# A change to a kernel

A Trainium2 kernel in raw Bass. Each change is traced through the code before it is run; then its result is given, and at the end why.

## The inputs

From the reference program:

~~~python
kernel_name = 'mk_xattn_seq_d1_seqx_r2_432b35'
~~~

The reference program's inputs, by name, type and shape:

~~~text
x: float32 [16, 256, 512]
ctx_1024: float32 [16, 256, 512]
fside_BxSx2_0: float32 [16, 256, 2]
fside_BxS2x2_0: float32 [16, 256, 2]
mask_BxS2_bf1: bool [16, 256]
L0_xattn_q_norm_g: float32 [512]
L0_xattn_q_norm_b: float32 [512]
L0_xattn_kv_norm_g: float32 [512]
L0_xattn_kv_norm_b: float32 [512]
L0_xattn_in_proj_w: float32 [1536, 512]
L0_xattn_in_proj_b: float32 [1536]
L0_xattn_out_proj_w: float32 [512, 512]
L0_xattn_out_proj_b: float32 [512]
L0_xattn_spatial_scale: float32 [16]
L0_xattn_spatial_offset: float32 [16]
L0_xattn_mlp_norm_g: float32 [512]
L0_xattn_mlp_norm_b: float32 [512]
L0_xattn_mlp_w1: float32 [2048, 512]
L0_xattn_mlp_b1: float32 [2048]
L0_xattn_mlp_w2: float32 [512, 2048]
L0_xattn_mlp_b2: float32 [512]
~~~

## The kernel

This version passes the check below. Parts that the changes do not touch are left out, as marked.

~~~python
from contextlib import ExitStack
import concourse.bass as bass
from concourse import mybir
F32 = mybir.dt.float32
F32R = mybir.dt.float32r
BF16 = mybir.dt.bfloat16
F16 = mybir.dt.float16
U8 = mybir.dt.uint8
ALU = mybir.AluOpType
ACT = mybir.ActivationFunctionType
P = 128
LN_EPS = 1e-05
P_SCALE = 2.0 ** 14
HI, LO = 0, 1
PASSES = ((HI, HI), (HI, LO), (LO, HI))
PV_PASSES = ((0, 0), (0, 1), (0, 2), (1, 0), (1, 1))
class Signal:
    def __init__(self, sem, step=1):
        self.sem, self.step, self.count = sem, step, 0
class Queue:
    def __init__(self):
        self.ops, self.seen = [], {}
    def wait(self, *marks):
        for mark in marks:
            if mark is None:
                continue
            signal, value = mark
            if self.seen.get(id(signal), 0) < value:
                self.seen[id(signal)] = value
                self.ops.append(lambda e, s=signal.sem, v=value: e.wait_ge(s, v))
    def do(self, make, signal=None):
        if signal is None:
            self.ops.append(make)
            return None
        signal.count += signal.step
        self.ops.append(lambda e, s=signal: make(e).then_inc(s.sem, s.step))
        return signal, signal.count
    def run(self, engine):
        for op in self.ops:
            op(engine)
def build_block(nc, x, ctx, tok_xy, q_xy, mask, w_qkv, w_o, w_1, w_2, cols, b_o, b_2, sp_scale, sp_offset, out, x1_dram):
    B, L, D = x.shape
    T = ctx.shape[1]
    H = sp_scale.shape[1]
    HD = D // H
    FF = w_1.shape[1]
    KT = D // P
    LC, TC = L // P, T // P
    HG, HPG = H // 4, 4
    MT = FF // P
    N_ITEMS = B * H
    GROUP_TOK = 512
    N_GROUPS = B * L // GROUP_TOK
    GT = GROUP_TOK // P
    SCORE_SCALE = float(HD) ** -0.5
    assert (L, T, D, HD, KT, HG) == (256, 256, 512, 32, 4, 4)
    es = ExitStack()
    with es:
        ARENA, ARENA_END = 16512, 229344
        at, top = {}, [ARENA]
        def sb(name, shape, dt, off=None):
            size = mybir.dt.size(dt)
            for n in shape[1:]:
                size *= n
            if off is None:
                off = top[0]
                top[0] += (size + 31) // 32 * 32
                assert top[0] <= ARENA_END, (name, top[0])
            at[name] = off
            return nc.alloc_sbuf_tensor_at(name, shape, dt, offset=off)
        ident = sb("ident", [P, P], F32)
        cols_sb = sb("cols", [P, cols.shape[1]], F32)
        scale_neg = sb("scale_neg", [P, H], F32)
        offset_sb = sb("offset", [P, H], F32)
        q_neg = sb("q_neg", [P, B * LC * 2], F32)
        gq = sb("gq", [P, KT], F32)
        bias_qkv = sb("bias_qkv", [P, 12], F32)
# ... lines 78 to 82 left out
        b_o_sb = sb("b_o", [P, D], F32)
        SOFT_RING, PT_RING, STACK_RING = 7, 6, 3
# ... lines 85 to 88 left out
        w_qkv_sb = sb("w_qkv_sb", [P, 2, KT, 3 * D], F32R)
        xT = sb("xT", [P, 2, 2, 2, KT, L], F32R)
        raw = sb("raw", [P, 4, D], F32)
        tok_rows = sb("tok_rows", [P, 2, T], F32)
        sq = sb("sq", [P, LC, T], F32)
        stack = sb("stack", [P, STACK_RING, HPG, 2, L], F32R)
        qk_parts = sb("qk_parts", [P, 3, 2, L], F32R)
        v_rest = sb("v_rest", [P, D], F32)
        soft = sb("soft", [P, SOFT_RING, LC, T], F32)
        pT = sb("pT", [P, PT_RING, 2, TC * L], F16)
        v_parts = sb("v_parts", [P, 2, TC, 3, D], BF16)
        dist = sb("dist", [P, 2, LC, T], F32)
        attnT = sb("attnT", [P, 2, 2, HG, L], F32R)
        w_o_sb = sb("w_o_sb", [P, 2, KT, D], F32R)
        mask_u8 = sb("mask_u8", [P, T], U8)
        mask_row = sb("mask_row", [P, 2, T], F32)
        CHUNKS, CHUNK = MT // 4, 4
        chunk_bytes = 2 * KT * CHUNK * P * 4
        w_1_sb = [sb(f"w_1_{c}", [P, 2, KT, CHUNK * P], F32R, at["w_qkv_sb"] + c * chunk_bytes) for c in range(CHUNKS)]
        w_2_at = (at["stack"] + chunk_bytes // 2, at["soft"], at["soft"] + chunk_bytes, at["w_o_sb"])
# ... lines 109 to 113 left out
        x1_g = [sb(f"x1_g{g}", [P, GT, D], F32, off) for g, off in enumerate((at["raw"], at["soft"] + 2 * chunk_bytes))]
# ... lines 115 to 122 left out
        def bank(name):
            return es.enter_context(nc.psum_tensor(name, [P, 512], F32))
        ps_s = [bank("ps_s0"), bank("ps_s1")]
        ps_pt = [bank("ps_pt0"), bank("ps_pt1")]
        ps_pv = bank("ps_pv")
        ps_tr = bank("ps_tr")
        ps_qk = bank("ps_qk")
        ps_vo = bank("ps_vo")
        def sig(name, step=1):
            return Signal(es.enter_context(nc.semaphore(name)), step)
        def dsig(name):
            return sig(name, 16)
        pe, act, dve, pool, sp = Queue(), Queue(), Queue(), Queue(), Queue()
        s_cols, s_small, s_bo = dsig("s_cols"), dsig("s_small"), dsig("s_bo")
        cols_in = sp.do(lambda e: e.dma_start(cols_sb[:], cols), s_cols)
        small_in = None
        for dst, src in ((scale_neg[:], sp_scale.to_broadcast([P, H])), (offset_sb[:], sp_offset.to_broadcast([P, H])),
                         (q_neg[:], q_xy)):
            small_in = sp.do(lambda e, d=dst, s=src: e.dma_start(d, s), s_small)
        bo_in = sp.do(lambda e: e.dma_start(b_o_sb[:], b_o.to_broadcast([P, D])), s_bo)
        G_Q, B_Q, G_KV, B_KV, B_IN, G_M, B_M, B_1 = 0, 4, 8, 12, 16, 28, 32, 36
        s_id, s_cst = sig("s_id"), sig("s_cst")
        pool.wait(pool.do(lambda e: e.memset(ident[:], 0.0), s_id))
        ident_done = pool.do(lambda e: e.affine_select(out=ident[:], in_=ident[:], compare_op=ALU.not_equal, fill=1.0,
                                                       base=0, pattern=[[-1, P]], channel_multiplier=1), s_id)
        pool.wait(ident_done)
        ones_done = pool.do(lambda e: e.memset(stack[96:97, :, :, 0, :].bitcast(F32), 1.0), s_id)
        pool.wait(ones_done)
        half_done = pool.do(lambda e: e.memset(neg_half[:], -0.5), s_id)
        dve.wait(cols_in, small_in)
        dve.do(lambda e: e.tensor_scalar(scale_neg[:], scale_neg[:], -1.0, None, ALU.mult), s_cst)
        gq_done = dve.do(lambda e: e.tensor_scalar(gq[:], cols_sb[:, G_Q:G_Q + KT], SCORE_SCALE, None, ALU.mult), s_cst)
        consts_done = dve.do(lambda e: e.tensor_scalar(q_neg[:], q_neg[:], -1.0, None, ALU.mult), s_cst)
        s_w = [dsig("s_w0"), dsig("s_w1")]
        s_w_hi, s_w_lo, s_bmm, s_bcol = sig("s_w_hi"), sig("s_w_lo"), sig("s_bmm"), sig("s_bcol")
        stages = (raw[:], soft[:, 0:4, :, :].rearrange("p a b c -> p a (b c)"))
        w_lo_done = {}
        bmm_done = None
        def weight_parts(sec, k):
            if sec < 3:
                return [w_qkv_sb[:, part, k, sec * D:(sec + 1) * D] for part in (HI, LO)]
            return [w_o_sb[:, part, k, :] for part in (HI, LO)]
        for sec in range(4):
            stage = stages[sec % 2]
            src = w_o if sec == 3 else w_qkv[:, sec * D:(sec + 1) * D]
            sp.wait(w_lo_done.get(sec - 2), bmm_done if sec >= 2 else None)
            w_in = sp.do(lambda e, d=stage, s=src.rearrange("(k p) n -> p k n", p=P): e.dma_start(d, s), s_w[sec % 2])
            if sec < 3:
                b_ln = B_Q if sec == 0 else B_KV
                pe.wait(w_in, cols_in)
                for m in range(KT):
                    for k in range(KT):
                        mm = lambda e, m=m, k=k, sec=sec, st=stage, b=b_ln: e.matmul(
                            ps_tr[:, sec * KT + m:sec * KT + m + 1], st[:, k, m * P:(m + 1) * P],
                            cols_sb[:, b + k:b + k + 1], start=(k == 0), stop=(k == KT - 1))
                        last = pe.do(mm, s_bmm if (m, k) == (KT - 1, KT - 1) else None)
                bmm_done = last
            act.wait(w_in, gq_done)
            dve.wait(w_in)
            for k in range(KT):
                hi, lo = weight_parts(sec, k)
                g = {0: gq[:, k:k + 1], 3: 1.0}.get(sec, cols_sb[:, G_KV + k:G_KV + k + 1])
                hi_done = act.do(lambda e, o=hi, i=stage[:, k, :], g=g: e.activation(o, i, ACT.Copy, scale=g), s_w_hi)
                dve.wait(hi_done, gq_done)
                w_lo_done[sec] = dve.do(lambda e, o=lo, i=stage[:, k, :], g=g, h=hi: e.scalar_tensor_tensor(
                    out=o, in0=i, scalar=g, in1=h.bitcast(F32), op0=ALU.mult, op1=ALU.subtract), s_w_lo)
        stage_free = (w_lo_done[3], w_lo_done[2], bmm_done)
        dve.wait(bmm_done)
        dve.wait(dve.do(lambda e: e.tensor_tensor(bias_qkv[:], ps_tr[:, 0:12], cols_sb[:, B_IN:B_IN + 12], ALU.add), s_bcol))
        bcol_done = dve.do(lambda e: e.tensor_scalar(bias_qkv[:, 0:KT], bias_qkv[:, 0:KT], SCORE_SCALE, None, ALU.mult), s_bcol)
        s_raw = [dsig(f"s_raw{i}") for i in range(4)]
        s_st, s_ag, s_ve, s_rs, s_ap = sig("s_st"), sig("s_ag"), sig("s_ve"), sig("s_rs"), sig("s_ap")
        s_xtr, s_xhi, s_xlo = sig("s_xtr"), sig("s_xhi"), sig("s_xlo")
# ... lines 196 to 198 left out
        s_xy, s_sq, s_d2, s_dist = dsig("s_xy"), sig("s_sq"), sig("s_d2"), sig("s_dist")
# ... lines 200 to 204 left out
        done = {}
        FIRST_USE = ("xlo_last", "qklo_last", "vo_free", "vc_last", "x1st_last", "gy_last")
        def got(*key):
            if key not in done and (key[0] in FIRST_USE or any(i < 0 for i in key[1:])):
                return None
            return done[key]
        CTX, X = 1, 0
        x_rows = x.rearrange("b (c p) d -> (b c) p d", p=P)
        c_rows = ctx.rearrange("b (c p) d -> (b c) p d", p=P)
        def load_tile(b, i):
            src = (x_rows if i < 2 else c_rows)[b * 2 + i % 2]
            sp.wait(got("xtr", b - 1, i), *(stage_free if b == 0 else ()))
            done["raw", b, i] = sp.do(lambda e: e.dma_start(raw[:, i, :], src), s_raw[i])
        def load_geometry(b):
            sp.wait(got("sq", b - 1))
            done["xy", b] = sp.do(lambda e, b=b: e.dma_start(
                tok_rows[:], tok_xy[b:b + 1].to_broadcast([P, 2, T])), s_xy)
            sp.wait(got("mrow_conv", b - 1))
            done["mask", b] = sp.do(lambda e, b=b: e.dma_start(mask_u8[96:97, :], mask[b:b + 1, :]), s_mu)
        def norm_stats(b, i):
            dve.wait(got("raw", b, i), got("ap", b - 1, i), got("rstd", b - 1, i // 2))
            st = dve.do(lambda e: e.bn_stats(stats[:, i, :], raw[:, i, :]), s_st)
            dve.wait(st)
            done["ag", b, i] = dve.do(lambda e: e.bn_aggr(mean_var[:, i, :], stats[:, i, :]), s_ag)
        def norm_eps(b, which):
            pair = slice(2 * which, 2 * which + 2)
            dve.wait(got("ag", b, 2 * which + 1), got("rstd", b - 1, which))
            done["ve", b, which] = dve.do(lambda e: e.tensor_scalar(
                var_eps[:, pair], mean_var[:, pair, 1], LN_EPS, None, ALU.add), s_ve)
        def norm_rstd(b, which):
            pair = slice(2 * which, 2 * which + 2)
            pool.wait(got("ve", b, which), half_done, got("ap", b - 1, 2 * which + 1))
            done["rstd", b, which] = pool.do(lambda e: e.tensor_tensor(rstd[:, pair], var_eps[:, pair], neg_half[:, pair], ALU.pow), s_rs)
        def norm_apply(b, i):
            dve.wait(got("rstd", b, i // 2))
            done["ap", b, i] = dve.do(lambda e: e.tensor_scalar(
                raw[:, i, :], raw[:, i, :], mean_var[:, i, 0:1], rstd[:, i:i + 1], ALU.subtract, ALU.mult), s_ap)
        def x_transpose(b, i):
            pe.wait(got("ap", b, i), got("xlo_last"), ident_done, bcol_done)
            for k in range(KT):
                tr = lambda e, i=i, k=k: e.transpose(ps_tr[:, k * P:(k + 1) * P], raw[:, i, k * P:(k + 1) * P], ident[:])
                last = pe.do(tr, s_xtr if k == KT - 1 else None)
            done["xtr", b, i] = last
# ... lines 248 to 255 left out
            done["xlo", b, i] = done["xlo_last",] = dve.do(lambda e, o=lo, s=src, h=hi: e.tensor_tensor(
                o, s, h.bitcast(F32), ALU.subtract), s_xlo)
        def qk_steps(G, which):
            b, hg = divmod(G, HG)
            ring = b % 2
            steps = []
            for k in range(KT):
                for wp, xp in PASSES:
                    first, last = (k, wp, xp) == (0, 0, 0), (k, wp, xp) == (KT - 1,) + PASSES[-1]
                    col = which * D + hg * P
                    mm = lambda e, k=k, wp=wp, xp=xp, f=first, l=last, c=col: e.matmul(
                        ps_qk[:, which * L:(which + 1) * L], w_qkv_sb[:, wp, k, c:c + P], xT[:, ring, which, xp, k, :], start=f, stop=l)
                    def step(mm=mm, f=first, l=last):
                        if f:
                            pe.wait(got("xlo", b, 2 * which + 1), got("qklo_last"), w_lo_done[1])
                        r = pe.do(mm, s_qk if l else None)
                        if l:
                            done["qk", G, which] = r
                    steps.append(step)
            return steps
        def qk_split(G):
# ... lines 277 to 280 left out
                his = slice(0, 2) if which else slice(1, 3)
                hi_of.append(qk_parts[:, his, which, :])
                lo_of.append(qk_parts[:, 2 if which else 0, which, :])
            act.wait(got("qk", G, 1), got("stack", G - 1), bcol_done)
            for which in range(2):
                twice = src[which].rearrange("p (o l) -> p o l", o=1).to_broadcast([P, 2, L])
                hi_done = act.do(lambda e, o=hi_of[which], i=twice, c=col[which]: e.activation(o, i, ACT.Identity, bias=c), s_qkhi)
            dve.wait(hi_done)
            for which in range(2):
                done["qklo", G] = done["qklo_last",] = dve.do(
# ... lines 291 to 302 left out
        def mask_steps(b):
            row, src = mask_row[96:97, b % 2, :], mask_u8[96:97, :]
            dve.wait(got("mask", b), got("stack", 4 * (b - 1) - 1))
            m1 = dve.do(lambda e: e.tensor_scalar(row, src, 0.0, -3.0e38, ALU.is_equal, ALU.mult), s_mrow)
            done["mrow_conv", b] = m1
            dve.wait(m1)
            done["mrow", b] = dve.do(lambda e: e.tensor_scalar(row, row, 3.0e38, None, ALU.mult), s_mrow)
        def v_steps(b, tt):
            ring = b % 2
            steps = []
            for k in range(KT):
                for xp, wp in PASSES:
                    first, last = (k, xp, wp) == (0, 0, 0), (k, xp, wp) == (KT - 1,) + PASSES[-1]
                    mm = lambda e, k=k, wp=wp, xp=xp, f=first, l=last: e.matmul(
                        ps_vo[:], xT[:, ring, 1, xp, k, tt * P:(tt + 1) * P], w_qkv_sb[:, wp, k, 2 * D:3 * D], start=f, stop=l)
                    def step(mm=mm, f=first, l=last):
                        if f:
                            pe.wait(got("xlo", b, 3), got("vo_free"), w_lo_done[2])
                        r = pe.do(mm, s_v if l else None)
                        if l:
                            done["vproj", b, tt] = r
                    steps.append(step)
            return steps
        def v_split(b, tt):
            first = v_parts[:, b % 2, tt, 0, :]
            act.wait(got("vproj", b, tt), got("pv", 4 * (b - 2) + 3))
            va = act.do(lambda e: e.activation(first, ps_vo[:], ACT.Copy), s_va)
            dve.wait(va, got("vc_last"))
            done["vr", b, tt] = done["vo_free",] = dve.do(lambda e: e.tensor_tensor(v_rest[:], ps_vo[:], first, ALU.subtract), s_vr)
        def v_second(b, tt):
            act.wait(got("vr", b, tt))
            done["vb", b, tt] = act.do(lambda e: e.activation(v_parts[:, b % 2, tt, 1, :], v_rest[:], ACT.Copy), s_vb)
        def v_third(b, tt):
            pool.wait(got("vb", b, tt))
            done["v", b, tt] = done["vc_last",] = pool.do(lambda e: e.tensor_tensor(
                v_parts[:, b % 2, tt, 2, :], v_rest[:], v_parts[:, b % 2, tt, 1, :], ALU.subtract), s_vc)
        def dist_square(b, c):
            act.wait(got("xy", b), consts_done, got("d2", b - 1), got("bias", H * (b - 1) - 1))
            for lc in range(LC):
                dst = (dist[:, b % 2, lc, :], sq[:, lc, :])[c]
                col = (b * LC + lc) * 2 + c
                done["sq", b] = act.do(lambda e, o=dst, q=col: e.activation(o, tok_rows[:, c, :], ACT.Square, bias=q_neg[:, q:q + 1]), s_sq)
        def dist_sum(b):
            dve.wait(got("sq", b))
            d = dist[:, b % 2, :, :]
            done["d2", b] = dve.do(lambda e: e.tensor_tensor(d, d, sq[:], ALU.add), s_d2)
        def dist_floor(b):
            dve.wait(got("d2", b))
            d = dist[:, b % 2, :, :]
            done["d2max", b] = dve.do(lambda e: e.tensor_scalar(d, d, 0.0, None, ALU.max), s_d2)
        def dist_sqrt(b):
            d = dist[:, b % 2, :, :]
            act.wait(got("d2max", b))
            done["dist", b] = act.do(lambda e: e.activation(d, d, ACT.Sqrt), s_dist)
        def bias_tile(i):
            b, h = divmod(i, H)
            pool.wait(got("dist", b), got("t", i - SOFT_RING), consts_done, *(stage_free if i < SOFT_RING else ()))
            done["bias", i] = pool.do(lambda e: e.tensor_scalar(
                soft[:, i % SOFT_RING, :, :], dist[:, b % 2, :, :], scale_neg[:, h:h + 1], offset_sb[:, h:h + 1], ALU.mult, ALU.add), s_bias)
        def scores(i):
            b, h = divmod(i, H)
            ring, j = (i // 4) % STACK_RING, i % 4
            pe.wait(got("stack", i // 4), got("max", i - 2))
            for lc in range(LC):
                mm = lambda e, lc=lc: e.matmul(ps_s[i % 2][:, lc * T:(lc + 1) * T], stack[0:97, ring, j, 0, lc * P:(lc + 1) * P],
                                               stack[0:97, ring, j, 1, :], start=True, stop=True)
                r = pe.do(mm, s_score if lc == LC - 1 else None)
            done["score", i] = r
        def score_max(i):
            dve.wait(got("score", i), got("bias", i), got("exp", i - SOFT_RING))
            for lc in range(LC):
                done["max", i] = done["max", i, lc] = dve.do(lambda e, lc=lc: e.tensor_tensor_reduce(
                    soft[:, i % SOFT_RING, lc, :], ps_s[i % 2][:, lc * T:(lc + 1) * T], soft[:, i % SOFT_RING, lc, :], -1.0, 3.0e38,
                    ALU.add, ALU.min, neg_max[:, i % SOFT_RING, lc:lc + 1]), s_max)
# ... lines 377 to 383 left out
        def inverse(i):
            dve.wait(got("exp", i), got("norm", i - SOFT_RING))
            done["inv", i] = dve.do(lambda e: e.reciprocal(row_inv[:, i % SOFT_RING, :], row_sum[:, i % SOFT_RING, :]), s_inv)
        def normalise(i):
            pool.wait(got("inv", i))
            for lc in range(LC):
                done["norm", i] = pool.do(lambda e, lc=lc: e.tensor_scalar(
                    soft[:, i % SOFT_RING, lc, :], soft[:, i % SOFT_RING, lc, :], row_inv[:, i % SOFT_RING, lc:lc + 1], P_SCALE, ALU.mult, ALU.mult), s_norm)
# ... lines 392 to 399 left out
        def p_parts(i):
            hi, lo = pT[:, i % PT_RING, 0, :], pT[:, i % PT_RING, 1, :]
            act.wait(got("t", i), got("pv", (i - PT_RING) // 4) if i >= PT_RING else None)
            hi_done = act.do(lambda e: e.activation(hi, ps_pt[i % 2][:], ACT.Copy), s_pthi)
            dve.wait(hi_done)
            done["ptlo", i] = dve.do(lambda e: e.tensor_tensor(lo, ps_pt[i % 2][:], hi, ALU.subtract), s_ptlo)
        ROUNDS = [(tc, pp, vp) for tc in range(TC) for pp, vp in PV_PASSES]
# ... lines 407 to 416 left out
            done["pv", G] = r
        def attn_scale(G):
            hg = G % HG
            dve.wait(got("pv", G), got("alo", G - 1), bcol_done)
            done["y", G] = dve.do(lambda e: e.tensor_scalar(
                attn_y[:], ps_pv[:, 0:L], 1.0 / P_SCALE, bias_qkv[:, 2 * KT + hg:2 * KT + hg + 1], ALU.mult, ALU.add), s_y)
        def attn_hi(G):
            b, hg = divmod(G, HG)
            act.wait(got("y", G), got("oproj", b - 2, 1))
            done["ahi", G] = act.do(lambda e: e.activation(attnT[:, b % 2, HI, hg, :], attn_y[:], ACT.Copy), s_ahi)
        def attn_lo(G):
            b, hg = divmod(G, HG)
            pool.wait(got("ahi", G))
            done["alo", G] = pool.do(lambda e: e.tensor_tensor(
                attnT[:, b % 2, LO, hg, :], attn_y[:], attnT[:, b % 2, HI, hg, :].bitcast(F32), ALU.subtract), s_alo)
        def o_steps(b, tt):
            steps = []
            for k in range(KT):
                for ap_, wp in PASSES:
                    first, last = (k, ap_, wp) == (0, 0, 0), (k, ap_, wp) == (KT - 1,) + PASSES[-1]
                    mm = lambda e, k=k, wp=wp, ap_=ap_, f=first, l=last: e.matmul(
                        ps_vo[:], attnT[:, b % 2, ap_, k, tt * P:(tt + 1) * P], w_o_sb[:, wp, k, :], start=f, stop=l)
                    def step(mm=mm, f=first, l=last):
                        if f:
                            pe.wait(got("alo", 4 * b + 3), got("vo_free"), w_lo_done[3])
                        r = pe.do(mm, s_o if l else None)
                        if l:
                            done["oproj", b, tt] = r
                    steps.append(step)
            return steps
        def load_residual(b, tt):
            sp.wait(got("x1st_last"))
            done["res", b, tt] = sp.do(lambda e: e.dma_start(x1_t[:], x_rows[b * 2 + tt]), s_res)
        def add_residual(b, tt):
            dve.wait(got("oproj", b, tt), got("res", b, tt))
            r = done["vo_free",] = dve.do(lambda e: e.tensor_tensor(x1_t[:], ps_vo[:], x1_t[:], ALU.add), s_x1)
            sp.wait(r)
            done["x1st", b, tt] = done["x1st_last",] = sp.do(lambda e: e.dma_start(x1_dram[b * 2 + tt], x1_t[:]), s_x1st)
        s_w1, s_w2 = [dsig(f"s_w1_{c}") for c in range(CHUNKS)], [dsig(f"s_w2_{c}") for c in range(CHUNKS)]
# ... lines 456 to 464 left out
        LAST_G, LAST_B, LAST_I = B * HG - 1, B - 1, B * H - 1
        def w1_load(c):
            sp.wait(got("qk", LAST_G, 1), got("vproj", LAST_B, 1))
            done["w1in", c] = sp.do(lambda e: e.dma_start(
                w_1_raw[c][:],
                w_1[:, c * CHUNK * P:(c + 1) * CHUNK * P].rearrange("(k p) n -> p k n", p=P)), s_w1[c])
        def w1_hi(c, k):
            act.wait(got("w1in", c))
            done["w1hi", c, k] = act.do(lambda e: e.activation(
                w_1_sb[c][:, HI, k, :], w_1_raw[c][:, k, :], ACT.Copy), s_w1hi)
        def w1_lo(c, k):
            dve.wait(got("w1hi", c, k))
            done["w1lo", c] = dve.do(lambda e: e.tensor_tensor(
                w_1_sb[c][:, LO, k, :], w_1_raw[c][:, k, :], w_1_sb[c][:, HI, k, :].bitcast(F32), ALU.subtract), s_w1lo)
        def w2_load(c):
            sp.wait(got(*(("score", LAST_I - HPG), ("pv", LAST_G), ("pv", LAST_G), ("oproj", LAST_B, 1))[c]))
            done["w2in", c] = sp.do(lambda e: e.dma_start(
                w_2_raw[c][:],
                w_2[c * CHUNK * P:(c + 1) * CHUNK * P, :].rearrange("(m p) n -> p m n", p=P)), s_w2[c])
# ... lines 484 to 491 left out
        def b2_load():
            sp.wait(got("bias", LAST_I))
            done["b2in",] = sp.do(lambda e: e.dma_start(b_2_sb[:], b_2.to_broadcast([P, D])), s_b2)
        def g_load(g):
            for i in range(GT):
                sp.wait(*[got("x1st", 2 * g + 1, tt) for tt in range(2)], got("gst", g - 2, i),
                        *(got("xtr", LAST_B, n) for n in range(4)) if g == 0 else (got("pv", LAST_G), got("bias", LAST_I)))
                done["gin", g, i] = sp.do(lambda e, i=i: e.dma_start(x1_g[g % 2][:, i, :], x1_dram[g * GT + i]), s_g[g % 2 * 4 + i])
        def g_bias(g, i):
            pool.wait(got("gin", g, i), bo_in)
            tile = x1_g[g % 2][:, i, :]
            done["gbo", g, i] = pool.do(lambda e: e.tensor_tensor(tile, tile, b_o_sb[:], ALU.add), s_gbo)
        def g_stats(g, i):
            dve.wait(got("gbo", g, i), *(got("gap", g - 1, n) for n in range(GT)), *(got("ap", LAST_B, n) for n in range(4)))
            st = dve.do(lambda e: e.bn_stats(stats[:, i, :], x1_g[g % 2][:, i, :]), s_gst)
            dve.wait(st)
            done["gag", g] = dve.do(lambda e: e.bn_aggr(mean_var[:, i, :], stats[:, i, :]), s_gag)
        def g_eps(g):
            dve.wait(got("gag", g), got("rstd", LAST_B, CTX), got("rstd", LAST_B, X))
            done["gve", g] = dve.do(lambda e: e.tensor_scalar(var_eps[:], mean_var[:, :, 1], LN_EPS, None, ALU.add), s_gve)
        def g_rstd(g):
            pool.wait(got("gve", g))
            done["grs", g] = pool.do(lambda e: e.tensor_tensor(rstd[:], var_eps[:], neg_half[:], ALU.pow), s_grs)
        def g_apply(g, i):
            prev = (g, i - 2) if i >= 2 else (g - 1, i + 2)
            dve.wait(got("grs", g), got("glo", *prev), got("sq", LAST_B), got("d2", LAST_B))
            done["gap", g, i] = dve.do(lambda e: e.tensor_scalar(
                x1_n[:, i % 2, :], x1_g[g % 2][:, i, :], mean_var[:, i, 0:1], rstd[:, i:i + 1], ALU.subtract, ALU.mult), s_gap)
        def g_transpose(g, i):
            bank = ps_tr if g == 0 else ps_pv
            pe.wait(got("gap", g, i), got("gy_last"), got("xlo_last"), got("y", LAST_G) if g else None)
            for k in range(KT):
                tr = lambda e, k=k: e.transpose(bank[:, k * P:(k + 1) * P], x1_n[:, i % 2, k * P:(k + 1) * P], ident[:])
                done["gtr", g, i] = pe.do(tr, s_gtr if k == KT - 1 else None)
# ... lines 526 to 540 left out
        def g_bias2(g, i):
            pool.wait(got("gap", g, i), got("b2in"))
            tile = x1_g[g % 2][:, i, :]
            done["xb", g, i] = pool.do(lambda e: e.tensor_tensor(tile, tile, b_2_sb[:], ALU.add), s_xb)
# ... lines 545 to 581 left out
        def mlp_side(s):
            g, m = divmod(s, MT)
            if g == 0:
                for c, first in ((2, 5), (3, 9)):
                    for k in (2 * (m - first), 2 * (m - first) + 1):
                        if 0 <= k < KT:
                            w1_hi(c, k)
                            w1_lo(c, k)
                if CHUNK < m:
                    w2_split(m - 1)
            if g == 1 and m == 0:
                w2_split(MT - 1)
            if 8 <= m < 12:
                g_bias2(g, m - 8)
            if g + 1 < N_GROUPS:
                if m == 4:
                    g_load(g + 1)
                if m in (6, 7):
                    g_bias(g + 1, 2 * (m - 6))
                    g_bias(g + 1, 2 * (m - 6) + 1)
                if m in (7, 8):
                    g_stats(g + 1, 2 * (m - 7))
                    g_stats(g + 1, 2 * (m - 7) + 1)
                if m == 9:
                    g_eps(g + 1)
                    g_rstd(g + 1)
                if m == 10:
                    g_apply(g + 1, 0)
                    g_apply(g + 1, 1)
                if 12 <= m < 14:
                    g_apply(g + 1, m - 10)
                if 11 <= m < 15:
                    g_transpose(g + 1, m - 11)
                    g_affine(g + 1, m - 11)
                    g_parts(g + 1, m - 11)
# ... lines 617 to 624 left out
                mlp_side(s)
        fill_vo, fill_qk = [], []
        ITEM, GROUP, BATCH = 1, HPG, H
        def fill(queue, n):
            for step in queue[:n]:
                step()
            del queue[:n]
        TILES = (2, 3, 0, 1)
        def tiles(first, step):
            return [(BATCH, first + 4 * n, lambda b, i=i: step(b, i)) for n, i in enumerate(TILES)]
        def halves(first, step, apart=4):
            return [(BATCH, first + apart * n, lambda b, n=n: step(b, n)) for n in range(2)]
        schedule = [
            (ITEM, -1, scores),
            (ITEM, 0, score_max),
            (ITEM, 2, inverse),
            (ITEM, 5, p_parts),
            (GROUP, -7, qk_split),
            (GROUP, -7, stack_copies),
            *halves(-10, v_split),
            *halves(30, add_residual),
            *tiles(-25, x_parts),
            (GROUP, 11, attn_scale),
            (ITEM, 1, exps),
            *halves(-9, v_second),
            (GROUP, 12, attn_hi),
            *tiles(-36, norm_stats),
            (BATCH, -31, lambda b: norm_eps(b, CTX)),
# ... lines 653 to 660 left out
            (BATCH, -2, dist_sqrt),
            (ITEM, 3, normalise),
            (ITEM, -1, bias_tile),
            *halves(-8, v_third),
            (GROUP, 12, attn_lo),
            (ITEM, 4, p_transpose),
            (GROUP, 9, attend),
            (GROUP, -10, lambda G: fill_qk.extend(qk_steps(G, 0) + qk_steps(G, 1))),
            *halves(-13, lambda b, tt: fill_vo.extend(v_steps(b, tt))),
            *halves(27, lambda b, tt: fill_vo.extend(o_steps(b, tt))),
            *tiles(-26, x_transpose),
            *tiles(-41, load_tile),
            (BATCH, -17, load_geometry),
            (BATCH, 20, lambda b: load_residual(b, 0)),
            (BATCH, 30, lambda b: load_residual(b, 1)),
        ]
        QK_FILL, VO_FILL = (6, 0, 12, 6), (5, 2, 0, 5)
        overlap = {}
        def once(slot, step, *args):
            overlap.setdefault(slot + N_ITEMS, []).append((step, args))
        once(-28, g_load, 0)
        for i in range(GT):
            once(-24 + i, g_bias, 0, i)
            once(-23 + i, g_stats, 0, i)
        once(-19, g_eps, 0)
        once(-18, g_rstd, 0)
        for i in range(GT):
            once((-17, -16, -9, -7)[i], g_apply, 0, i)
            once(-12 + 2 * i, g_transpose, 0, i)
            once(-11 + 2 * i, g_affine, 0, i)
            once(-10 + 2 * i, g_parts, 0, i)
        for c in range(CHUNKS):
            once(-11 + 2 * c, w1_load, c)
        for k in range(KT):
            for c in range(2):
                once(-7 + KT * c + k, w1_hi, c, k)
                once(-6 + KT * c + k, w1_lo, c, k)
        once(-4, w2_load, 0)
        for m in range(CHUNK):
            once(1 + m, w2_split, m)
        once(-2, mlp_up, 0)
        once(-1, mlp_up, 1)
        once(2, mlp_gelu, 0)
        once(2, mlp_gelu, 1)
        once(3, mlp_up, 2)
        once(3, mlp_gelu, 2)
        once(6, w2_load, 1)
        once(6, w2_load, 2)
        once(6, b2_load)
        once(18, w2_load, 3)
        FIRST_MLP_SLOT, FIRST_MLP_STEP = 5, 5
        LAST_SLOT = N_ITEMS - H + 35
        for slot in range(min(first for _, first, _ in schedule), LAST_SLOT):
            for every, first, step in schedule:
                k, rest = divmod(slot - first, every)
                if rest == 0 and 0 <= k < N_ITEMS // every:
                    step(k)
            for step, args in overlap.get(slot, ()):
                step(*args)
            fill(fill_qk, QK_FILL[slot % HPG])
            fill(fill_vo, VO_FILL[slot % HPG])
# ... lines 722 to 734 left out
def kernel(**inputs):
# ... lines 736 to 740 left out
    B, L, D = x.shape
    def columns(v):
        return v.reshape(-1, P).T
# ... lines 744 to 762 left out
    for name, v in lay.items():
        arrays[f"in_{name}"] = np.ascontiguousarray(v)
        aps.append(nc.dram_tensor(f"in_{name}", v.shape, mybir.dt.from_np(v.dtype), kind="ExternalInput").ap())
    out = nc.dram_tensor("out_0", x.shape, F32, kind="ExternalOutput").ap()
    x1 = nc.dram_tensor("x1_scratch", (B * L // P, P, D), F32).ap()
# ... lines 768 to 770 left out
~~~

## The check

Each version is built for the chip and then run in the instruction-level simulator with its race detector on. The run must end, and the outputs must be finite and agree with the reference within bounds. A version can fail by a data race, a semaphore race, a deadlock, NaN or inf, wrong values, a read of memory that it has not written, or a refusal by the build. The simulator fills memory that was never written with NaN and refuses most reads of bytes that still belong to an earlier tile. The race detector takes semaphore waits and drains, with what follows from them, as order. Queue order serves between TensorE's matmuls and transposes, except in the row-tile case below; on another engine it does not order a compute instruction's write after an earlier compute instruction's read, whatever the distance. It also counts as data races, when nothing orders them, two engines on one PSUM bank and 32-partition quadrant, reads included; two matmuls from different row tiles of one tiling mode into one bank and quadrant; and two Pool instructions in which different Q7 cores both read or both write the same 16 partitions, the cores being counted from each operand's start partition. A wait on an engine's compute instruction covers its earlier compute instructions. Most reads of SBUF or PSUM bytes last written under another tensor's name are refused, padding included.

## Change 1, to the kernel above

~~~diff
--- before.py
+++ after.py
@@ -102,6 +102,9 @@
         w_o_sb = sb("w_o_sb", [P, 2, KT, D], F32R)
         mask_u8 = sb("mask_u8", [P, T], U8)
         mask_row = sb("mask_row", [P, 2, T], F32)
+        w_stage = [sb(f"w_stage{i}", [P, KT, D], F32, off) for i, off in enumerate((at["attnT"], at["attnT"] + KT * D * 4, at["pT"]))]
+        bias_row = sb("bias_row", [P, 3, D], F32, at["v_parts"])
+        bias_w = sb("bias_w", [P, 3 * KT], F32, at["dist"])
         CHUNKS, CHUNK = MT // 4, 4
         chunk_bytes = 2 * KT * CHUNK * P * 4
         w_1_sb = [sb(f"w_1_{c}", [P, 2, KT, CHUNK * P], F32R, at["w_qkv_sb"] + c * chunk_bytes) for c in range(CHUNKS)]
@@ -135,13 +138,9 @@
         pe, act, dve, pool, sp = Queue(), Queue(), Queue(), Queue(), Queue()
         s_cols, s_small, s_bo = dsig("s_cols"), dsig("s_small"), dsig("s_bo")
         cols_in = sp.do(lambda e: e.dma_start(cols_sb[:], cols), s_cols)
-        small_in = None
-        for dst, src in ((scale_neg[:], sp_scale.to_broadcast([P, H])), (offset_sb[:], sp_offset.to_broadcast([P, H])),
-                         (q_neg[:], q_xy)):
-            small_in = sp.do(lambda e, d=dst, s=src: e.dma_start(d, s), s_small)
-        bo_in = sp.do(lambda e: e.dma_start(b_o_sb[:], b_o.to_broadcast([P, D])), s_bo)
         G_Q, B_Q, G_KV, B_KV, B_IN, G_M, B_M, B_1 = 0, 4, 8, 12, 16, 28, 32, 36
         s_id, s_cst = sig("s_id"), sig("s_cst")
+        SMALL = ((scale_neg[:], sp_scale.to_broadcast([P, H])), (offset_sb[:], sp_offset.to_broadcast([P, H])), (q_neg[:], q_xy))
         pool.wait(pool.do(lambda e: e.memset(ident[:], 0.0), s_id))
         ident_done = pool.do(lambda e: e.affine_select(out=ident[:], in_=ident[:], compare_op=ALU.not_equal, fill=1.0,
                                                        base=0, pattern=[[-1, P]], channel_multiplier=1), s_id)
@@ -149,47 +148,8 @@
         ones_done = pool.do(lambda e: e.memset(stack[96:97, :, :, 0, :].bitcast(F32), 1.0), s_id)
         pool.wait(ones_done)
         half_done = pool.do(lambda e: e.memset(neg_half[:], -0.5), s_id)
-        dve.wait(cols_in, small_in)
-        dve.do(lambda e: e.tensor_scalar(scale_neg[:], scale_neg[:], -1.0, None, ALU.mult), s_cst)
+        dve.wait(cols_in)
         gq_done = dve.do(lambda e: e.tensor_scalar(gq[:], cols_sb[:, G_Q:G_Q + KT], SCORE_SCALE, None, ALU.mult), s_cst)
-        consts_done = dve.do(lambda e: e.tensor_scalar(q_neg[:], q_neg[:], -1.0, None, ALU.mult), s_cst)
-        s_w = [dsig("s_w0"), dsig("s_w1")]
-        s_w_hi, s_w_lo, s_bmm, s_bcol = sig("s_w_hi"), sig("s_w_lo"), sig("s_bmm"), sig("s_bcol")
-        stages = (raw[:], soft[:, 0:4, :, :].rearrange("p a b c -> p a (b c)"))
-        w_lo_done = {}
-        bmm_done = None
-        def weight_parts(sec, k):
-            if sec < 3:
-                return [w_qkv_sb[:, part, k, sec * D:(sec + 1) * D] for part in (HI, LO)]
-            return [w_o_sb[:, part, k, :] for part in (HI, LO)]
-        for sec in range(4):
-            stage = stages[sec % 2]
-            src = w_o if sec == 3 else w_qkv[:, sec * D:(sec + 1) * D]
-            sp.wait(w_lo_done.get(sec - 2), bmm_done if sec >= 2 else None)
-            w_in = sp.do(lambda e, d=stage, s=src.rearrange("(k p) n -> p k n", p=P): e.dma_start(d, s), s_w[sec % 2])
-            if sec < 3:
-                b_ln = B_Q if sec == 0 else B_KV
-                pe.wait(w_in, cols_in)
-                for m in range(KT):
-                    for k in range(KT):
-                        mm = lambda e, m=m, k=k, sec=sec, st=stage, b=b_ln: e.matmul(
-                            ps_tr[:, sec * KT + m:sec * KT + m + 1], st[:, k, m * P:(m + 1) * P],
-                            cols_sb[:, b + k:b + k + 1], start=(k == 0), stop=(k == KT - 1))
-                        last = pe.do(mm, s_bmm if (m, k) == (KT - 1, KT - 1) else None)
-                bmm_done = last
-            act.wait(w_in, gq_done)
-            dve.wait(w_in)
-            for k in range(KT):
-                hi, lo = weight_parts(sec, k)
-                g = {0: gq[:, k:k + 1], 3: 1.0}.get(sec, cols_sb[:, G_KV + k:G_KV + k + 1])
-                hi_done = act.do(lambda e, o=hi, i=stage[:, k, :], g=g: e.activation(o, i, ACT.Copy, scale=g), s_w_hi)
-                dve.wait(hi_done, gq_done)
-                w_lo_done[sec] = dve.do(lambda e, o=lo, i=stage[:, k, :], g=g, h=hi: e.scalar_tensor_tensor(
-                    out=o, in0=i, scalar=g, in1=h.bitcast(F32), op0=ALU.mult, op1=ALU.subtract), s_w_lo)
-        stage_free = (w_lo_done[3], w_lo_done[2], bmm_done)
-        dve.wait(bmm_done)
-        dve.wait(dve.do(lambda e: e.tensor_tensor(bias_qkv[:], ps_tr[:, 0:12], cols_sb[:, B_IN:B_IN + 12], ALU.add), s_bcol))
-        bcol_done = dve.do(lambda e: e.tensor_scalar(bias_qkv[:, 0:KT], bias_qkv[:, 0:KT], SCORE_SCALE, None, ALU.mult), s_bcol)
         s_raw = [dsig(f"s_raw{i}") for i in range(4)]
         s_st, s_ag, s_ve, s_rs, s_ap = sig("s_st"), sig("s_ag"), sig("s_ve"), sig("s_rs"), sig("s_ap")
         s_xtr, s_xhi, s_xlo = sig("s_xtr"), sig("s_xhi"), sig("s_xlo")
@@ -211,9 +171,56 @@
         CTX, X = 1, 0
         x_rows = x.rearrange("b (c p) d -> (b c) p d", p=P)
         c_rows = ctx.rearrange("b (c p) d -> (b c) p d", p=P)
+        SEC_Q, SEC_K, SEC_V, SEC_O = range(4)
+        STAGE = {SEC_Q: 1, SEC_K: 0, SEC_V: 2, SEC_O: 0}
+        s_w = [dsig(f"s_w{sec}") for sec in range(4)]
+        s_w_hi, s_w_lo = sig("s_w_hi"), sig("s_w_lo")
+        s_brow, s_brow_sb, s_bcol_in, s_bcol = sig("s_brow"), sig("s_brow_sb"), dsig("s_bcol_in"), sig("s_bcol")
+        ps_brow = {SEC_Q: ps_s[0], SEC_K: ps_s[1], SEC_V: ps_pt[0]}
+        def small_load():
+            for dst, src in SMALL:
+                small_in = sp.do(lambda e, d=dst, s=src: e.dma_start(d, s), s_small)
+            done["bo",] = sp.do(lambda e: e.dma_start(b_o_sb[:], b_o.to_broadcast([P, D])), s_bo)
+            dve.wait(small_in)
+            dve.do(lambda e: e.tensor_scalar(scale_neg[:], scale_neg[:], -1.0, None, ALU.mult), s_cst)
+            done["small",] = dve.do(lambda e: e.tensor_scalar(q_neg[:], q_neg[:], -1.0, None, ALU.mult), s_cst)
+        def weight_load(sec):
+            src = w_o if sec == SEC_O else w_qkv[:, sec * D:(sec + 1) * D]
+            sp.wait(*(got("wlo", SEC_K), got("brow", SEC_K)) if sec == SEC_O else ())
+            done["win", sec] = sp.do(lambda e: e.dma_start(w_stage[STAGE[sec]][:], src.rearrange("(k p) n -> p k n", p=P)), s_w[sec])
+        def weight_bias(sec):
+            pe.wait(got("win", sec), cols_in)
+            b_ln = B_Q if sec == SEC_Q else B_KV
+            for k in range(KT):
+                mm = lambda e, k=k: e.matmul(
+                    ps_brow[sec][0:1, :], cols_sb[:, b_ln + k:b_ln + k + 1],
+                    w_stage[STAGE[sec]][:, k, :].rearrange("p (m q) -> p q m", m=KT), start=(k == 0), stop=(k == KT - 1))
+                done["brow", sec] = pe.do(mm, s_brow if k == KT - 1 else None)
+            act.wait(got("brow", sec))
+            row = bias_row[0:1, sec, :]
+            copied = act.do(lambda e: e.activation(row, ps_brow[sec][0:1, :], ACT.Copy), s_brow_sb)
+            sp.wait(copied)
+            done["bcol_in", sec] = sp.do(lambda e: e.dma_start(bias_w[:, sec * KT:(sec + 1) * KT], row), s_bcol_in)
+        def bias_column(sec):
+            part = slice(sec * KT, (sec + 1) * KT)
+            dve.wait(got("bcol_in", sec))
+            r = dve.do(lambda e: e.tensor_tensor(bias_qkv[:, part], bias_w[:, part], cols_sb[:, B_IN + sec * KT:B_IN + (sec + 1) * KT], ALU.add), s_bcol)
+            if sec == SEC_Q:
+                dve.wait(r)
+                r = dve.do(lambda e: e.tensor_scalar(bias_qkv[:, part], bias_qkv[:, part], SCORE_SCALE, None, ALU.mult), s_bcol)
+            done["bcol", sec] = r
+        def weight_split(sec, k):
+            raw_w = w_stage[STAGE[sec]][:, k, :]
+            hi, lo = [w_o_sb[:, part, k, :] if sec == SEC_O else w_qkv_sb[:, part, k, sec * D:(sec + 1) * D] for part in (HI, LO)]
+            g = {SEC_Q: gq[:, k:k + 1], SEC_O: 1.0}.get(sec, cols_sb[:, G_KV + k:G_KV + k + 1])
+            act.wait(got("win", sec), gq_done)
+            hi_done = act.do(lambda e: e.activation(hi, raw_w, ACT.Copy, scale=g), s_w_hi)
+            dve.wait(hi_done)
+            done["wlo", sec] = dve.do(lambda e: e.scalar_tensor_tensor(
+                out=lo, in0=raw_w, scalar=g, in1=hi.bitcast(F32), op0=ALU.mult, op1=ALU.subtract), s_w_lo)
         def load_tile(b, i):
             src = (x_rows if i < 2 else c_rows)[b * 2 + i % 2]
-            sp.wait(got("xtr", b - 1, i), *(stage_free if b == 0 else ()))
+            sp.wait(got("xtr", b - 1, i))
             done["raw", b, i] = sp.do(lambda e: e.dma_start(raw[:, i, :], src), s_raw[i])
         def load_geometry(b):
             sp.wait(got("sq", b - 1))
@@ -240,7 +247,7 @@
             done["ap", b, i] = dve.do(lambda e: e.tensor_scalar(
                 raw[:, i, :], raw[:, i, :], mean_var[:, i, 0:1], rstd[:, i:i + 1], ALU.subtract, ALU.mult), s_ap)
         def x_transpose(b, i):
-            pe.wait(got("ap", b, i), got("xlo_last"), ident_done, bcol_done)
+            pe.wait(got("ap", b, i), got("xlo_last"), ident_done)
             for k in range(KT):
                 tr = lambda e, i=i, k=k: e.transpose(ps_tr[:, k * P:(k + 1) * P], raw[:, i, k * P:(k + 1) * P], ident[:])
                 last = pe.do(tr, s_xtr if k == KT - 1 else None)
@@ -267,7 +274,7 @@
                         ps_qk[:, which * L:(which + 1) * L], w_qkv_sb[:, wp, k, c:c + P], xT[:, ring, which, xp, k, :], start=f, stop=l)
                     def step(mm=mm, f=first, l=last):
                         if f:
-                            pe.wait(got("xlo", b, 2 * which + 1), got("qklo_last"), w_lo_done[1])
+                            pe.wait(got("xlo", b, 2 * which + 1), got("qklo_last"), got("wlo", SEC_Q), got("wlo", SEC_K))
                         r = pe.do(mm, s_qk if l else None)
                         if l:
                             done["qk", G, which] = r
@@ -281,7 +288,7 @@
                 his = slice(0, 2) if which else slice(1, 3)
                 hi_of.append(qk_parts[:, his, which, :])
                 lo_of.append(qk_parts[:, 2 if which else 0, which, :])
-            act.wait(got("qk", G, 1), got("stack", G - 1), bcol_done)
+            act.wait(got("qk", G, 1), got("stack", G - 1), got("bcol", SEC_Q), got("bcol", SEC_K))
             for which in range(2):
                 twice = src[which].rearrange("p (o l) -> p o l", o=1).to_broadcast([P, 2, L])
                 hi_done = act.do(lambda e, o=hi_of[which], i=twice, c=col[which]: e.activation(o, i, ACT.Identity, bias=c), s_qkhi)
@@ -317,7 +324,7 @@
                         ps_vo[:], xT[:, ring, 1, xp, k, tt * P:(tt + 1) * P], w_qkv_sb[:, wp, k, 2 * D:3 * D], start=f, stop=l)
                     def step(mm=mm, f=first, l=last):
                         if f:
-                            pe.wait(got("xlo", b, 3), got("vo_free"), w_lo_done[2])
+                            pe.wait(got("xlo", b, 3), got("vo_free"), got("wlo", SEC_V))
                         r = pe.do(mm, s_v if l else None)
                         if l:
                             done["vproj", b, tt] = r
@@ -325,7 +332,7 @@
             return steps
         def v_split(b, tt):
             first = v_parts[:, b % 2, tt, 0, :]
-            act.wait(got("vproj", b, tt), got("pv", 4 * (b - 2) + 3))
+            act.wait(got("vproj", b, tt), got("pv", 4 * (b - 2) + 3), got("bcol_in", SEC_V) if b == 0 else None)
             va = act.do(lambda e: e.activation(first, ps_vo[:], ACT.Copy), s_va)
             dve.wait(va, got("vc_last"))
             done["vr", b, tt] = done["vo_free",] = dve.do(lambda e: e.tensor_tensor(v_rest[:], ps_vo[:], first, ALU.subtract), s_vr)
@@ -337,7 +344,7 @@
             done["v", b, tt] = done["vc_last",] = pool.do(lambda e: e.tensor_tensor(
                 v_parts[:, b % 2, tt, 2, :], v_rest[:], v_parts[:, b % 2, tt, 1, :], ALU.subtract), s_vc)
         def dist_square(b, c):
-            act.wait(got("xy", b), consts_done, got("d2", b - 1), got("bias", H * (b - 1) - 1))
+            act.wait(got("xy", b), got("small"), got("d2", b - 1), got("bias", H * (b - 1) - 1))
             for lc in range(LC):
                 dst = (dist[:, b % 2, lc, :], sq[:, lc, :])[c]
                 col = (b * LC + lc) * 2 + c
@@ -356,7 +363,7 @@
             done["dist", b] = act.do(lambda e: e.activation(d, d, ACT.Sqrt), s_dist)
         def bias_tile(i):
             b, h = divmod(i, H)
-            pool.wait(got("dist", b), got("t", i - SOFT_RING), consts_done, *(stage_free if i < SOFT_RING else ()))
+            pool.wait(got("dist", b), got("t", i - SOFT_RING), got("small"))
             done["bias", i] = pool.do(lambda e: e.tensor_scalar(
                 soft[:, i % SOFT_RING, :, :], dist[:, b % 2, :, :], scale_neg[:, h:h + 1], offset_sb[:, h:h + 1], ALU.mult, ALU.add), s_bias)
         def scores(i):
@@ -417,7 +424,7 @@
             done["pv", G] = r
         def attn_scale(G):
             hg = G % HG
-            dve.wait(got("pv", G), got("alo", G - 1), bcol_done)
+            dve.wait(got("pv", G), got("alo", G - 1), got("bcol", SEC_V))
             done["y", G] = dve.do(lambda e: e.tensor_scalar(
                 attn_y[:], ps_pv[:, 0:L], 1.0 / P_SCALE, bias_qkv[:, 2 * KT + hg:2 * KT + hg + 1], ALU.mult, ALU.add), s_y)
         def attn_hi(G):
@@ -438,7 +445,7 @@
                         ps_vo[:], attnT[:, b % 2, ap_, k, tt * P:(tt + 1) * P], w_o_sb[:, wp, k, :], start=f, stop=l)
                     def step(mm=mm, f=first, l=last):
                         if f:
-                            pe.wait(got("alo", 4 * b + 3), got("vo_free"), w_lo_done[3])
+                            pe.wait(got("alo", 4 * b + 3), got("vo_free"), got("wlo", SEC_O))
                         r = pe.do(mm, s_o if l else None)
                         if l:
                             done["oproj", b, tt] = r
@@ -498,7 +505,7 @@
                         *(got("xtr", LAST_B, n) for n in range(4)) if g == 0 else (got("pv", LAST_G), got("bias", LAST_I)))
                 done["gin", g, i] = sp.do(lambda e, i=i: e.dma_start(x1_g[g % 2][:, i, :], x1_dram[g * GT + i]), s_g[g % 2 * 4 + i])
         def g_bias(g, i):
-            pool.wait(got("gin", g, i), bo_in)
+            pool.wait(got("gin", g, i), got("bo"))
             tile = x1_g[g % 2][:, i, :]
             done["gbo", g, i] = pool.do(lambda e: e.tensor_tensor(tile, tile, b_o_sb[:], ALU.add), s_gbo)
         def g_stats(g, i):
@@ -625,6 +632,8 @@
                 mlp_side(s)
         fill_vo, fill_qk = [], []
         ITEM, GROUP, BATCH = 1, HPG, H
+        def v_fill(b, tt):
+            fill_vo.extend(v_steps(b, tt))
         def fill(queue, n):
             for step in queue[:n]:
                 step()
@@ -634,6 +643,8 @@
             return [(BATCH, first + 4 * n, lambda b, i=i: step(b, i)) for n, i in enumerate(TILES)]
         def halves(first, step, apart=4):
             return [(BATCH, first + apart * n, lambda b, n=n: step(b, n)) for n in range(2)]
+        def v_halves(first, step):
+            return [(BATCH, first + 4 * n, lambda b, n=n: step(b, n) if b else None) for n in range(2)]
         schedule = [
             (ITEM, -1, scores),
             (ITEM, 0, score_max),
@@ -641,12 +652,12 @@
             (ITEM, 5, p_parts),
             (GROUP, -7, qk_split),
             (GROUP, -7, stack_copies),
-            *halves(-10, v_split),
+            *v_halves(-10, v_split),
             *halves(30, add_residual),
             *tiles(-25, x_parts),
             (GROUP, 11, attn_scale),
             (ITEM, 1, exps),
-            *halves(-9, v_second),
+            *v_halves(-9, v_second),
             (GROUP, 12, attn_hi),
             *tiles(-36, norm_stats),
             (BATCH, -31, lambda b: norm_eps(b, CTX)),
@@ -661,12 +672,12 @@
             (BATCH, -2, dist_sqrt),
             (ITEM, 3, normalise),
             (ITEM, -1, bias_tile),
-            *halves(-8, v_third),
+            *v_halves(-8, v_third),
             (GROUP, 12, attn_lo),
             (ITEM, 4, p_transpose),
             (GROUP, 9, attend),
             (GROUP, -10, lambda G: fill_qk.extend(qk_steps(G, 0) + qk_steps(G, 1))),
-            *halves(-13, lambda b, tt: fill_vo.extend(v_steps(b, tt))),
+            *v_halves(-13, v_fill),
             *halves(27, lambda b, tt: fill_vo.extend(o_steps(b, tt))),
             *tiles(-26, x_transpose),
             *tiles(-41, load_tile),
@@ -675,47 +686,67 @@
             (BATCH, 30, lambda b: load_residual(b, 1)),
         ]
         QK_FILL, VO_FILL = (6, 0, 12, 6), (5, 2, 0, 5)
-        overlap = {}
+        single = {}
         def once(slot, step, *args):
-            overlap.setdefault(slot + N_ITEMS, []).append((step, args))
-        once(-28, g_load, 0)
+            single.setdefault(slot, []).append((step, args))
+        FIRST_SLOT = -41
+        once(-29, weight_load, SEC_K)
+        once(-29, small_load)
+        once(-28, weight_load, SEC_Q)
+        once(-19, weight_load, SEC_V)
+        once(-12, weight_load, SEC_O)
+        once(-22, weight_bias, SEC_K)
+        once(-14, weight_bias, SEC_Q)
+        once(-7, weight_bias, SEC_V)
+        once(-12, bias_column, SEC_K)
+        once(-8, bias_column, SEC_Q)
+        once(5, bias_column, SEC_V)
+        for k in range(KT):
+            once(-24 + k, weight_split, SEC_K, k)
+            once(-20 + k, weight_split, SEC_Q, k)
+            once(-9 + k, weight_split, SEC_V, k)
+            once(-4 + k, weight_split, SEC_O, k)
+        for tt in range(TC):
+            for slot, step in ((-5, v_fill), (-2, v_split), (-1, v_second), (0, v_third)):
+                once(slot + 4 * tt, step, 0, tt)
+        once(N_ITEMS - 28, g_load, 0)
         for i in range(GT):
-            once(-24 + i, g_bias, 0, i)
-            once(-23 + i, g_stats, 0, i)
-        once(-19, g_eps, 0)
-        once(-18, g_rstd, 0)
+            once(N_ITEMS - 24 + i, g_bias, 0, i)
+            once(N_ITEMS - 23 + i, g_stats, 0, i)
+        once(N_ITEMS - 19, g_eps, 0)
+        once(N_ITEMS - 18, g_rstd, 0)
         for i in range(GT):
-            once((-17, -16, -9, -7)[i], g_apply, 0, i)
-            once(-12 + 2 * i, g_transpose, 0, i)
-            once(-11 + 2 * i, g_affine, 0, i)
-            once(-10 + 2 * i, g_parts, 0, i)
+            once(N_ITEMS + (-17, -16, -9, -7)[i], g_apply, 0, i)
+            once(N_ITEMS - 12 + 2 * i, g_transpose, 0, i)
+            once(N_ITEMS - 11 + 2 * i, g_affine, 0, i)
+            once(N_ITEMS - 10 + 2 * i, g_parts, 0, i)
         for c in range(CHUNKS):
-            once(-11 + 2 * c, w1_load, c)
+            once(N_ITEMS - 11 + 2 * c, w1_load, c)
         for k in range(KT):
             for c in range(2):
-                once(-7 + KT * c + k, w1_hi, c, k)
-                once(-6 + KT * c + k, w1_lo, c, k)
-        once(-4, w2_load, 0)
+                once(N_ITEMS - 7 + KT * c + k, w1_hi, c, k)
+                once(N_ITEMS - 6 + KT * c + k, w1_lo, c, k)
+        once(N_ITEMS - 4, w2_load, 0)
         for m in range(CHUNK):
-            once(1 + m, w2_split, m)
-        once(-2, mlp_up, 0)
-        once(-1, mlp_up, 1)
-        once(2, mlp_gelu, 0)
-        once(2, mlp_gelu, 1)
-        once(3, mlp_up, 2)
-        once(3, mlp_gelu, 2)
-        once(6, w2_load, 1)
-        once(6, w2_load, 2)
-        once(6, b2_load)
-        once(18, w2_load, 3)
+            once(N_ITEMS + 1 + m, w2_split, m)
+        once(N_ITEMS - 2, mlp_up, 0)
+        once(N_ITEMS - 1, mlp_up, 1)
+        once(N_ITEMS + 2, mlp_gelu, 0)
+        once(N_ITEMS + 2, mlp_gelu, 1)
+        once(N_ITEMS + 3, mlp_up, 2)
+        once(N_ITEMS + 3, mlp_gelu, 2)
+        once(N_ITEMS + 6, w2_load, 1)
+        once(N_ITEMS + 6, w2_load, 2)
+        once(N_ITEMS + 6, b2_load)
+        once(N_ITEMS + 18, w2_load, 3)
         FIRST_MLP_SLOT, FIRST_MLP_STEP = 5, 5
         LAST_SLOT = N_ITEMS - H + 35
-        for slot in range(min(first for _, first, _ in schedule), LAST_SLOT):
+        for slot in range(FIRST_SLOT, LAST_SLOT):
             for every, first, step in schedule:
                 k, rest = divmod(slot - first, every)
                 if rest == 0 and 0 <= k < N_ITEMS // every:
                     step(k)
-            for step, args in overlap.get(slot, ()):
+            for step, args in single.get(slot, ()):
                 step(*args)
             fill(fill_qk, QK_FILL[slot % HPG])
             fill(fill_vo, VO_FILL[slot % HPG])
~~~

### Trace

1. The hunks, in order.
- Allocations: `w_stage` 0 and 1 over `attnT`, 2 over `pT`; `bias_row` over `v_parts`; `bias_w` over `dist`.
- Start-up: the small loads, the four-section weight loop, `stage_free` and the bias add go away. `dve.wait(cols_in)` stays.
- New functions: `small_load`, `weight_load`, `weight_bias`, `bias_column`, `weight_split`, with semaphores `s_w[0..3]`, `s_brow`, `s_brow_sb`, `s_bcol_in`, `s_bcol`, and rows in `ps_s[0]`, `ps_s[1]`, `ps_pt[0]`.
- `load_tile`, `x_transpose`, `qk_steps`, `qk_split`, `v_steps`, `v_split`, `dist_square`, `bias_tile`, `attn_scale`, `o_steps`, `g_bias`: waits dropped, replaced by `got(...)` or, in `v_split`, added.
- Schedule: batch 0 of V moves to single slots; `overlap` becomes `single` with absolute slots; the loop starts at -41.

2. Sizes. One stage is 4·512·4 = 8192 B. `attnT` is 2·2·4·256·4 = 16384 B, so stages 0 and 1 fit. `pT` is 6·2·512·2 = 12288 B, so stage 2 fits. `bias_row` is 6144 B, exactly the batch-0 half of `v_parts`. `bias_w` is 48 B at the first bytes of `dist`, which is `dist[:, 0, 0, 0:12]`. No arena growth.

3. Does every `got` find its key? `small` and `bo` are set at -29, before any use of `dist_square` that `load_geometry` at -17 permits. `wlo` K is complete at -21, Q at -17, and `qk_steps` starts at -10. `wlo` V completes at -6; `v_fill` is at -5. The V fills at slots -5, -4, -3 take 5+5+2 = 12 steps, so `vproj 0,0` exists at -2. For tt=1, slots -1, 0, 1 give 12 and `v_split` is at 2. `v_third` runs at 0 and 4, before `attend` at 9. `bcol V` at 5 precedes `attn_scale` at 11. All present.

4. Stage reuse. SEC_O overwrites stage 0 after SEC_K: `sp.wait(*(got("wlo", SEC_K), got("brow", SEC_K)) ...)`. The low part's DVE instruction follows `hi_done` on ACT, so both readers and PE are covered. Stage 2 against `p_parts(0)` at slot 5: PE waited for `wlo V` in `v_steps` at -5, ahead of the transposes queued at 4, and `p_parts` waits for `t`. `attn_hi(0)` at 12 waits for `y`, a DVE instruction after all splits at -1. These close.

5. PSUM rows. `ps_s[1]` and `ps_s[0]` are read by ACT copies at -22 and -14. `scores(0)` at -1 waits for `stack` 0, whose chain passes through `hi_done` of ACT at -7, later in ACT's queue. The V row in `ps_pt[0]` is copied at -7, and `p_transpose` comes at 4; its waits are left out, though PE's `scores` and V steps on the way wait for later work. The matmul is fp32, N = 512, one bank, one output partition: legal.

6. The row's order. The moving operand is `p (m q) -> p q m`, so row element 4q+m holds column m·128+q. The copy of 512 elements into `bias_w[:, 4 columns]` puts element 4q+m at partition q, column m, which is what `bias_qkv[:, sec*KT+m]` needs. Source shape is [1, 512] and destination [128, 4]; whether the builder accepts that is not in the printed lines.

7. Semaphore `s_bcol_in`. `dsig` has step 16 and one counter, so
`done["bcol_in", sec] = sp.do(... e.dma_start(bias_w[:, ...], row), s_bcol_in)`
gives K at slot -22 the mark 16, Q at -14 the mark 32, V at -7 the mark 48. `bias_column(K)` at -12 waits for ≥16, Q at -8 for ≥32, V for ≥48. Can K's wait be met by Q's increments? That needs Q's DMA to be issued possibly before K's has landed.

8. What precedes Q's DMA on SP: `sp.wait(copied)`, where `copied` is ACT's copy after PE's `brow Q`. PE waited for `win Q` and `cols_in`. The first waits on K's transfer are DVE's at slot -12 and, through `bcol`, ACT's in `qk_split` at -7. Both are queued after slot -14. No wait on `s_bcol_in` itself stands ahead of Q's issue, and no earlier-queued instruction can depend on the DVE wait that comes later. So no wait on `s_bcol_in` itself keeps K's and Q's DMAs apart. By the Trainium skill's DMA page on why a DMA increments by 16, two in-flight DMAs sharing a semaphore let an intermediate wait pass from the other's engine completions before the first has fully landed.

9. Comparison with the other shared DMA semaphores. `s_small` has three DMAs but only the total 48 is awaited: sound. `s_w` now has one per section. `s_raw[i]` repeats only after `xtr` of the earlier batch, which followed its load. `s_xy` repeats after `sq`. `s_g` has eight. Only `s_bcol_in` has intermediate marks with no wait on the semaphore itself between its first two DMAs.

10. `bias_w` against `dist`. V's four columns are bytes 32..47 of `dist[:, 0]`. They are written by the DMA of slot -7 and read by DVE in `bias_column(V)` at slot 5. `dist_sqrt(0)` is queued at -2 and writes `dist[:, 0]` on ACT; `bias_tile(0..15)` read it from slot -1 to 14. `dist_square(0)` waits only for `xy`, `small` and keys of earlier batches. `v_split` has `got("bcol_in", SEC_V)` for `bias_row`; nothing comparable protects `dist`. Does some placement save it? The bytes must hold the V bias until slot 5 and the distances from before -2, so none does. The DMA is also unordered against `dist_sqrt` and the first Pool reads: a data race, or a read under another name. The same holds for K's DVE read at -12 against ACT's squares, whose exact slots are left out.

11. Other places. `load_tile` loses `stage_free`; `raw` is no longer a stage, so nothing is owed. `bias_tile` loses it too; `soft` likewise. `x_transpose` loses `bcol_done`; the bias no longer sits in `ps_tr`. `gq_done` is on DVE before the splits. No cycle appears: SP's new waits at -22, -14, -7 and -12 name ACT, PE and DVE work queued by then, which depends on earlier loads.

12. Weighing. Two faults are forecast: the shared `s_bcol_in` (step 8) and the `dist` overlay (step 10), which is certain. The first would show between the DMAs of -22 and -14 and the DVE wait of -12, near the start of the run. The V-bias collision comes at slot -7 and after, and the K/Q overlap with the squares probably after Q's DMA as well. The forecast is a semaphore race met first, with a data race on `dist` as the close second.

Verdict before the run: it fails with a semaphore race (chance of passing: 4 in 100).

### Result

The version failed with a data race.

~~~text
RaceCondition: Single-core race (core 0)
WRITE(bias_w_85) without proper synchronization with prior op WRITE(dist_76) which is Activation instruction #15, but this WRITE is only synchronized with Activation instructions through #13. The current op is SDMA packets on HWDGE queue of SP (qSPDynamicHW) engines 0,1,2,3,4,5,6,7,8,9,10,11,12,13,14,15 (#18 on engine 0).
Prior Instruction I-1065 : ACT Activation wait:S[s_cst]>=3 out=[dt.float32@dist_76_set:[[1024, 128], [1, 256]]] in=[dt.float32@tok_rows_68_set:[[512, 128], [1, 256]], dt.float32@q_neg_53_set:[[64, 128], [1, 1]], 1, 0] func=ActivationFunctionType.Square  update:S[s_sq]++1
Current Instruction I-138 :  SP DMACopy wait:S[s_brow_sb]>=2 out=[dt.float32@bias_w_85_set:[[12, 128], [1, 1], [1, 4]]] in=[dt.float32@bias_row_84_set:[[1536, 1], [4, 128], [1, 4]]] queue=qSPDynamicHW mode=Copy oob_is_err=True cce_op=AluOpType.bypass single_packet=False ant_dge_precooked=False  update:S[s_bcol_in]+=16
~~~

## Trying a fix

Step 10 found this overlay. `I-138` is Q's DMA (`s_brow_sb>=2`) writing `bias_w_85`; `I-1065`, ACT #15, is a `Square` into `dist_76`, beyond the #13 covered. Landing in `bias_qkv` removes the overlay; one semaphore per section also closes step 8.

~~~diff
--- before.py
+++ after.py
@@ -105,5 +105,4 @@
         w_stage = [sb(f"w_stage{i}", [P, KT, D], F32, off) for i, off in enumerate((at["attnT"], at["attnT"] + KT * D * 4, at["pT"]))]
         bias_row = sb("bias_row", [P, 3, D], F32, at["v_parts"])
-        bias_w = sb("bias_w", [P, 3 * KT], F32, at["dist"])
         CHUNKS, CHUNK = MT // 4, 4
         chunk_bytes = 2 * KT * CHUNK * P * 4
@@ -176,5 +175,6 @@
         s_w = [dsig(f"s_w{sec}") for sec in range(4)]
         s_w_hi, s_w_lo = sig("s_w_hi"), sig("s_w_lo")
-        s_brow, s_brow_sb, s_bcol_in, s_bcol = sig("s_brow"), sig("s_brow_sb"), dsig("s_bcol_in"), sig("s_bcol")
+        s_brow, s_brow_sb, s_bcol = sig("s_brow"), sig("s_brow_sb"), sig("s_bcol")
+        s_bcol_in = [dsig(f"s_bcol_in{sec}") for sec in range(3)]
         ps_brow = {SEC_Q: ps_s[0], SEC_K: ps_s[1], SEC_V: ps_pt[0]}
         def small_load():
@@ -201,9 +201,9 @@
             copied = act.do(lambda e: e.activation(row, ps_brow[sec][0:1, :], ACT.Copy), s_brow_sb)
             sp.wait(copied)
-            done["bcol_in", sec] = sp.do(lambda e: e.dma_start(bias_w[:, sec * KT:(sec + 1) * KT], row), s_bcol_in)
+            done["bcol_in", sec] = sp.do(lambda e: e.dma_start(bias_qkv[:, sec * KT:(sec + 1) * KT], row), s_bcol_in[sec])
         def bias_column(sec):
             part = slice(sec * KT, (sec + 1) * KT)
             dve.wait(got("bcol_in", sec))
-            r = dve.do(lambda e: e.tensor_tensor(bias_qkv[:, part], bias_w[:, part], cols_sb[:, B_IN + sec * KT:B_IN + (sec + 1) * KT], ALU.add), s_bcol)
+            r = dve.do(lambda e: e.tensor_tensor(bias_qkv[:, part], bias_qkv[:, part], cols_sb[:, B_IN + sec * KT:B_IN + (sec + 1) * KT], ALU.add), s_bcol)
             if sec == SEC_Q:
                 dve.wait(r)
~~~

`bias_qkv` is also 12 floats per partition, so each section has its own columns, nothing reads them before `bcol`, and the arena does not grow. With split semaphores, `v_split` still follows the K and Q row reads, because `qk_split(0)` on ACT waited for both `bcol` marks. Two more semaphores are used. The remaining risk is an overlay fault later in the run, perhaps in lines left out; a pass is likely. Chance of passing: 82 in 100.

The patched version passed the check.

The run confirms that the patched lines pass together; a chip run was not made, and neither the new landing place nor the split semaphores were tested alone. Using `bias_qkv` itself cures the overlay and needs no scratch tensor or new wait. The separate semaphores take away the sharing that step 8 asked about. The cost is two semaphores; the late loads and their overlap remain, and the printed lines show no other place to mend.

## Why change 1 failed

The rule is the check's own: a DMA's write and another engine's write of the same bytes need an order from semaphore waits or from what follows from them. Q's DMA waited for ACT's copy of the row, which does not cover the `Square`, a later instruction in ACT's queue, and the `Square` waited for no bias mark. Before the change the bias never lay in `dist`: PE formed it in `ps_tr`, and DVE added it straight into `bias_qkv`.

A chip would be harmed too, by the code alone: V's bias must last until `bias_column(V)`, while the distances need the same bytes, so one is lost on any timing.

The trace in hindsight. Step 12 went wrong. Step 10 had found the `dist` overlay, but step 12 put the semaphore race first.

Steps 8 and 9 hold by the printed order only this far: Q's increments are not ordered after K's wait. It was step 12 that took this as what the checker would report first. The first run stopped at the overlay, and the patched version has one semaphore per section. By the Trainium skill's DMA page, two DMAs in flight on one semaphore can fill each other's count. V's DMA is not in flight with K's or Q's: its copy on ACT stands behind `qk_split`, which waits for `got("bcol", SEC_Q)`.

Step 10 dwelt on V, and step 12 placed the overlap of K and Q with the squares "probably after Q's DMA"; the run stopped at that DMA itself. The printed code gave more weight to the overlay: `dist_square` names no `bcol` mark, and no timing lets V's bias and the distances share the bytes.

To carry over. When a scratch tensor is overlaid on a live buffer, compare its first write and last read with the buffer's uses before and after, and look on each side for an order that comes from waits or drains, or from what follows from them. If the lifetimes overlap, no wait helps and the values are wrong on any timing. A DMA semaphore shared by transfers that nothing orders, with a wait for an intermediate mark, goes wrong only on some timings, but it is still a fault to mend.
